# A change to a kernel

A Trainium2 kernel in Tile for eight cores. Each change is traced through the code before it is run; then its result is given, and at the end why.

## The inputs

From the reference program:

~~~python
kernel_name = 'mk_macaron_d1_jaxref_r8_9150ee'
~~~

The reference program's inputs, by name, type and shape, before any split over the cores:

~~~text
L0_attn_x: bfloat16 [1, 2048, 128]
L0_attn_Wd_q_w: bfloat16 [128, 64]
L0_attn_Wd_q_b: bfloat16 [64]
L0_attn_Wu_q_w: bfloat16 [64, 128]
L0_attn_Wu_q_b: bfloat16 [128]
L0_attn_Wq_r_w: bfloat16 [64, 128]
L0_attn_Wq_r_b: bfloat16 [128]
L0_attn_Wk_r_w: bfloat16 [128, 128]
L0_attn_Wk_r_b: bfloat16 [128]
L0_attn_Wd_kv_w: bfloat16 [128, 64]
L0_attn_Wd_kv_b: bfloat16 [64]
L0_attn_Wu_k_w: bfloat16 [64, 128]
L0_attn_Wu_k_b: bfloat16 [128]
L0_attn_Wu_v_w: bfloat16 [64, 128]
L0_attn_Wu_v_b: bfloat16 [128]
L0_attn_Wo_w: bfloat16 [128, 128]
L0_attn_Wo_b: bfloat16 [128]
L0_ffn_Wr: bfloat16 [128, 9]
L0_ffn_Wg: bfloat16 [9, 128, 352]
L0_ffn_Wu: bfloat16 [9, 128, 352]
L0_ffn_Wd: bfloat16 [9, 352, 128]
~~~

## The kernel

This version passes the check below.

~~~python
import numpy as np
import concourse.bass as bass
from concourse import mybir
F32 = mybir.dt.float32
F16 = mybir.dt.float16
BF16 = mybir.dt.bfloat16
U32 = mybir.dt.uint32
AF = mybir.ActivationFunctionType
ALU = mybir.AluOpType
PSUM = bass.MemoryType.PSUM
R = 8
P = 128
D = 128
NCH = 2
E = 9
I = 352
H = 16
HD = 8
VW = 9 * H
KVW = P + VW
HSC = 2.0 ** -8
CWS = 0.5 / HSC
ISC = 1.0 / 12.0
GRP = [list(range(R))]
def input_shard_spec():
    return {"L0_attn_x": (None, ("core_a", "core_b", "hbm"), None)}
def _rope_table():
    ids = np.arange(64, dtype=np.float32)
    theta = (np.float32(10000.0) ** (np.float32(-2.0) * ids)) / np.float32(64)
    pos = (
        256 * np.arange(R)[:, None, None]
        + 2 * np.arange(P)[None, None, :]
        + np.arange(NCH)[None, :, None]
    ).astype(np.float32)
    ang = pos[..., None] * theta.astype(np.float32)
    c = np.repeat(np.cos(ang), 2, axis=-1)
    s = np.repeat(np.sin(ang), 2, axis=-1)
    t = np.stack([c, s], axis=2).astype(np.float32)
    return np.ascontiguousarray(t.transpose(4, 0, 1, 2, 3))
def _const_table():
    t = np.zeros((P, 2 * P + H + E), np.float32)
    t[:, 0:P] = np.eye(P)
    for i in range(64):
        t[2 * i + 1, P + 2 * i] = -1.0
        t[2 * i, P + 2 * i + 1] = 1.0
    for p in range(P):
        t[p, 2 * P + p // HD] = 1.0
    t[:, 2 * P + H :] = np.arange(E)
    return t
class Group:
    def __init__(self, idx, k, p0, n):
        self.idx, self.k, self.p0, self.n = idx, k, p0, n
def kernel(tc, ins, outs):
    nc = tc.nc
    g = {k.replace("L0_", ""): v for k, v in ins.items()}
    out = outs[0]
    rope_d = nc.inline_tensor(_rope_table(), name="rope_tab")
    const_d = nc.inline_tensor(_const_table(), name="const_tab")
    pid = nc.sync.partition_id()
    PE, POOL = mybir.EngineType.PE, mybir.EngineType.Pool
    groups = [Group(0, 0, 0, 128), Group(1, 1, 0, 64), Group(2, 1, 64, 64)]
    with (
        tc.sbuf_pool(name="const", bufs=1) as cp,
        tc.sbuf_pool(name="work", bufs=1) as wp,
        tc.tile_pool(name="psc", bufs=2, space=PSUM) as sp,
        tc.tile_pool(name="pso", bufs=1, space=PSUM) as op,
        tc.tile_pool(name="pp", bufs=1, space=PSUM) as pp,
        tc.tile_pool(name="prp", bufs=4) as prp,
        tc.tile_pool(name="hp", bufs=6) as hp,
    ):
        neghalf = cp.tile([P, 1], F32, name="neghalf")
        warm = cp.tile([P, 1], F32, name="warm")
        zeros = cp.tile([P, 512], F16, name="zeros")
        nc.vector.memset(zeros[:], 0.0)
        x_bf = cp.tile([P, NCH, D], BF16, name="x_bf")
        cst = cp.tile([P, 2 * P + H + E], F32, name="cst")
        ident, swp = cst[:, 0:P], cst[:, P : 2 * P]
        mask16, iota = cst[:, 2 * P : 2 * P + H], cst[:, 2 * P + H :]
        wr_bf = cp.tile([P, E], BF16, name="wr_bf")
        wr = cp.tile([P, E], F32, name="wr")
        wg = cp.tile([P, E, I], BF16, name="wg")
        wu = cp.tile([P, E, I], BF16, name="wu")
        wd = cp.tile([P, E, 3, D], BF16, name="wd")
        rope = cp.tile([P, NCH, 2, P], F32, name="rope")
        wdq = cp.tile([P, 2, 64], BF16, name="wdq")
        wq2 = cp.tile([64, 2, P], BF16, name="wq2")
        wkv2 = cp.tile([64, 2, P], BF16, name="wkv2")
        wkr = cp.tile([P, P], BF16, name="wkr")
        wo = cp.tile([P, P], BF16, name="wo")
        woeo = cp.tile([64, 2, P], BF16, name="woeo")
        bd = cp.tile([64, 2], BF16, name="bd")
        brow = cp.tile([1, 6, P], BF16, name="brow")
        x0 = cp.tile([P, NCH, D], F32, name="x0")
        kv = [cp.tile([P, KVW], F16, name=f"kv{k}") for k in range(NCH)]
        kva = [cp.tile([P, R, KVW], F16, name=f"kva{k}") for k in range(NCH)]
        maskc = cp.tile([P, H, P], F16, name="maskc")
        one1 = cp.tile([1, P], BF16, name="one1")
        nc.sync.dma_start(out=x_bf[:], in_=g["attn_x"][0].rearrange("(p k) d -> p k d", k=NCH))
        nc.scalar.dma_start(out=cst[:], in_=const_d[:, :])
        nc.scalar.dma_start(out=wkv2[:, 0], in_=g["attn_Wu_k_w"][:, :])
        nc.scalar.dma_start(out=wkv2[:, 1], in_=g["attn_Wu_v_w"][:, :])
        for a, b in ((0, 2), (2, 5), (5, 9)):
            nc.sync.dma_start(out=wg[:, a:b], in_=g["ffn_Wg"][a:b].rearrange("e h i -> h e i"))
            nc.sync.dma_start(out=wu[:, a:b], in_=g["ffn_Wu"][a:b].rearrange("e h i -> h e i"))
            nc.sync.dma_start(
                out=wd[:, a:b, 0:2], in_=g["ffn_Wd"][a:b, 0:256, :].rearrange("e (p k) d -> p e k d", k=2)
            )
            nc.sync.dma_start(out=wd[32:128, a:b, 2], in_=g["ffn_Wd"][a:b, 256:352, :].rearrange("e p d -> p e d"))
        nc.sync.dma_start(out=rope[:], in_=rope_d[:, bass.ds(pid, 1)].rearrange("f r k c p -> f (r k) c p"))
        nc.sync.dma_start(out=bd[:, 0:1], in_=g["attn_Wd_q_b"].rearrange("(p o) -> p o", o=1))
        nc.sync.dma_start(out=bd[:, 1:2], in_=g["attn_Wd_kv_b"].rearrange("(p o) -> p o", o=1))
        for par in range(2):
            nc.sync.dma_start(
                out=woeo[:, par],
                in_=g["attn_Wo_w"].rearrange("(i par d) o -> par i d o", par=2, d=HD)[par],
            )
        def layernorm(x, xn, n, tag):
            st = wp.tile([P, 6], F32, name=f"st{tag}")
            mv = wp.tile([P, 2], F32, name=f"mv{tag}")
            nc.vector.bn_stats(out=st[0:n], in_=x)
            nc.vector.bn_aggr(out=mv[0:n], in_=st[0:n])
            ve = wp.tile([P, 1], F32, name=f"ve{tag}")
            nc.vector.tensor_scalar_add(ve[0:n], mv[0:n, 1:2], 1e-5)
            rs = wp.tile([P, 1], F32, name=f"rs{tag}")
            nc.gpsimd.tensor_tensor(out=rs[0:n], in0=ve[0:n], in1=neghalf[0:n], op=ALU.pow)
            nc.vector.tensor_scalar(
                out=xn, in0=x, scalar1=mv[0:n, 0:1], scalar2=rs[0:n], op0=ALU.subtract, op1=ALU.mult
            )
        def router(xnT32, cw, n, tag):
            lg = pp.tile([P, E], F32, name="lg", tag="misc")
            nc.tensor.matmul(lg[0:n], lhsT=xnT32, rhs=wr[:], start=True, stop=True)
            mx = wp.tile([P, 8], F32, name=f"mx{tag}")
            nc.vector.max(out=mx[0:n], in_=lg[0:n])
            d = wp.tile([P, 1], F32, name=f"d{tag}")
            nc.vector.tensor_sub(d[0:n], mx[0:n, 0:1], mx[0:n, 1:2])
            th = wp.tile([P, 1], F32, name=f"th{tag}")
            nc.scalar.activation(out=th[0:n], in_=d[0:n], func=AF.Tanh, scale=0.5)
            ix = wp.tile([P, 8], U32, name=f"ix{tag}")
            nc.vector.max_index(out=ix[0:n], in_max=mx[0:n], in_values=lg[0:n])
            ixf = wp.tile([P, 2], F32, name=f"ixf{tag}")
            nc.vector.tensor_copy(ixf[0:n], ix[0:n, 0:2])
            w = wp.tile([P, 2], F32, name=f"w{tag}")
            for j, s in ((0, 0.5), (1, -0.5)):
                nc.vector.tensor_scalar(
                    out=w[0:n, j : j + 1], in0=th[0:n], scalar1=s * CWS, scalar2=0.5 * CWS, op0=ALU.mult, op1=ALU.add
                )
            c2 = wp.tile([P, 2, E], F32, name=f"c2{tag}")
            for j in range(2):
                nc.vector.tensor_scalar(
                    out=c2[0:n, j], in0=iota[0:n], scalar1=ixf[0:n, j : j + 1], scalar2=w[0:n, j : j + 1],
                    op0=ALU.is_equal, op1=ALU.mult,
                )
            nc.vector.tensor_add(cw, c2[0:n, 0], c2[0:n, 1])
        def transposes(xn, xnT32, xnT16, n):
            tp = pp.tile([P, P], F32, name="tp", tag="misc")
            nc.tensor.transpose(tp[:, 0:n], xn, ident[0:n, 0:n])
            nc.vector.tensor_copy(xnT16, tp[:, 0:n])
            if xnT32 is not None:
                nc.scalar.copy(xnT32, tp[:, 0:n])
        def ffn(gu, yt, rhs, cw, x, acc, last, n, silu):
            per = 512 // n
            items = [(e, kk) for e in range(E) for kk in range(3)]
            hid = {}
            def group(its):
                w = len(its) * n
                gp, up = gu()
                for s, (e, kk) in enumerate(its):
                    for wt, dst in ((wg, gp), (wu, up)):
                        lhs = wt[:, e, kk:256:2] if kk < 2 else wt[:, e, 224:352]
                        nc.tensor.matmul(dst[:, s * n : (s + 1) * n], lhsT=lhs, rhs=rhs, start=True, stop=True)
                    if s % max(1, P // n):
                        yield
                    elif n == P:
                        yield
                h = hp.tile([P, 512], F16, name="h", tag="h")
                sl = hp.tile([P, 512], F32, name="sl", tag="sl")
                if silu:
                    nc.scalar.activation(out=sl[:, 0:w], in_=gp[:, 0:w], func=AF.Silu)
                    sc = HSC
                else:
                    th = hp.tile([P, 512], F32, name="th", tag="th")
                    nc.scalar.activation(out=th[:, 0:w], in_=gp[:, 0:w], func=AF.Tanh, scale=0.5)
                    nc.vector.scalar_tensor_tensor(
                        out=sl[:, 0:w], in0=th[:, 0:w], scalar=1.0, in1=gp[:, 0:w], op0=ALU.add, op1=ALU.mult
                    )
                    sc = 0.5 * HSC
                nc.vector.scalar_tensor_tensor(
                    out=h[:, 0:w], in0=up[:, 0:w], scalar=sc, in1=sl[:, 0:w], op0=ALU.mult, op1=ALU.mult
                )
                for s, it in enumerate(its):
                    hid[it] = (h, s * n)
            def down(e):
                y = yt()
                for kk in range(3):
                    h, off = hid[(e, kk)]
                    nc.tensor.matmul(y[0:n], lhsT=h[:, off : off + n], rhs=wd[:, e, kk], start=kk == 0, stop=kk == 2)
                nc.vector.scalar_tensor_tensor(
                    out=last if e == E - 1 else acc, in0=y[0:n], scalar=cw[:, e : e + 1], in1=x if e == 0 else acc,
                    op0=ALU.mult, op1=ALU.add,
                )
            done, ready = 0, 0
            for i in range(0, 27, per):
                its = items[i : i + per]
                yield from group(its)
                while done < ready:
                    down(done)
                    done += 1
                    yield
                ready = (i + len(its)) // 3
            while done < E:
                down(done)
                done += 1
                yield
        def run(gen, n=None):
            for i, _ in enumerate(gen):
                if n is not None and i + 1 >= n:
                    return
        def weave(main, filler, n):
            for _ in main:
                run(filler, n)
        xn = cp.tile([P, NCH, D], F32, name="xn")
        xnT32 = cp.tile([P, NCH, P], F32, name="xnT32")
        xnT16 = cp.tile([P, NCH, P], F16, name="xnT16")
        cw = cp.tile([P, NCH, E], F32, name="cw")
        x1 = cp.tile([P, NCH, D], F32, name="x1")
        x1n = cp.tile([P, NCH, D], F32, name="x1n")
        x1nT = cp.tile([P, NCH, P], F16, name="x1nT")
        x1b = cp.tile([P, NCH, D], F32, name="x1b")
        q16 = cp.tile([P, NCH, P], F16, name="q16")
        for G in groups:
            i, n = G.idx, G.n
            G.qm = cp.tile([P, H, n], F16, name=f"qm{i}")
            G.x2 = cp.tile([P, D], F32, name=f"x2_{i}")
            G.x3 = cp.tile([P, D], F32, name=f"x3_{i}")
            G.xn = cp.tile([P, D], F32, name=f"xn_{i}")
            G.xnT32 = cp.tile([P, n], F32, name=f"xnT32_{i}")
            G.xnT16 = cp.tile([P, n], F16, name=f"xnT16_{i}")
            G.cw = cp.tile([P, E], F32, name=f"cw_{i}")
            G.xo = cp.tile([n, D], BF16, name=f"xo_{i}")
            G.every = cp.tile([n, R, D], BF16, name=f"every_{i}")
            if G.p0:
                G.x1t = cp.tile([n, D], F32, name=f"x1t_{i}")
                G.x1b = G.x1t[:]
            else:
                G.x1b = x1b[0:n, G.k]
        wq_all = cp.tile([P, 3, P], F16, name="wq_all")
        wk_all = cp.tile([P, 3, P], F16, name="wk_all")
        wv = cp.tile([P, P], F16, name="wv")
        bcol = cp.tile([P, 5], F32, name="bcol")
        bsw = cp.tile([P, 2], F32, name="bsw")
        bvo_bc = cp.tile([P, P], F32, name="bvo_bc")
        ident16 = cp.tile([P, P], F16, name="ident16")
        identb = cp.tile([P, P], BF16, name="identb")
        def swap_cols(dst, src):
            d2 = dst.rearrange("p (i two) -> p i two", two=2)
            s2 = src.rearrange("p (i two) -> p i two", two=2)
            nc.gpsimd.tensor_scalar_mul(d2[:, :, 0], s2[:, :, 1], -1.0)
            nc.gpsimd.tensor_copy(d2[:, :, 1], s2[:, :, 0])
        def fold():
            tq = pp.tile([64, 2, P], BF16, name="tq", tag="misc")
            nc.tensor.transpose(tq[:, 0], wdq[:, 0], identb[:])
            nc.tensor.transpose(tq[:, 1], wdq[:, 1], identb[:])
            wdT = cp.tile([64, 2, P], BF16, name="wdT")
            nc.scalar.copy(wdT[:], tq[:])
            yield
            f2 = pp.tile([P, 2, P], F32, name="f2", tag="misc")
            nc.tensor.matmul(f2[:].rearrange("p a b -> p (a b)"), lhsT=wdT[:, 1], rhs=wkv2[:].rearrange("p a b -> p (a b)"), start=True, stop=True)
            nc.scalar.copy(wk_all[:, 0], f2[:, 0])
            nc.scalar.copy(wv[:], f2[:, 1])
            nc.gpsimd.tensor_copy(wk_all[:, 1], wkr[:])
            swap_cols(wk_all[:, 2], wk_all[:, 1])
            yield
            f1 = pp.tile([P, 2, P], F32, name="f1", tag="misc")
            nc.tensor.matmul(f1[:].rearrange("p a b -> p (a b)"), lhsT=wdT[:, 0], rhs=wq2[:].rearrange("p a b -> p (a b)"), start=True, stop=True)
            nc.scalar.copy(wq_all[:, 0:2], f1[:])
            swap_cols(wq_all[:, 2], wq_all[:, 1])
            yield
            b1 = pp.tile([P, 5], F32, name="b1", tag="misc")
            for n, (wt, bc) in enumerate(((wq2[:, 0], 0), (wq2[:, 1], 0), (wkv2[:, 0], 1), (None, 0), (wkv2[:, 1], 1))):
                if wt is not None:
                    nc.tensor.matmul(b1[:, n : n + 1], lhsT=wt, rhs=bd[:, bc : bc + 1], start=True, stop=False)
                nc.tensor.matmul(b1[:, n : n + 1], lhsT=brow[:, n], rhs=one1[:, 0:1], start=wt is None, stop=True)
            nc.scalar.copy(bcol[:], b1[:])
            yield
            b2 = pp.tile([P, 2], F32, name="b2", tag="misc")
            nc.tensor.matmul(b2[:], lhsT=swp, rhs=bcol[:, 1:4:2], start=True, stop=True)
            nc.scalar.copy(bsw[:], b2[:])
            bv = cp.tile([P, 1], F16, name="bv")
            nc.gpsimd.tensor_copy(bv[:], bcol[:, 4:5])
            yield
            b3 = pp.tile([P, P], F32, name="b3", tag="misc")
            nc.tensor.matmul(b3[:], lhsT=bv[:].to_broadcast([P, P]), rhs=wo[:], start=True, stop=False)
            nc.tensor.matmul(b3[:], lhsT=one1[:], rhs=brow[:, 5], start=False, stop=True)
            nc.scalar.copy(bvo_bc[:], b3[:])
            yield
        def rot(wall, bc, bs, k, dst):
            ps = pp.tile([P, 3, P], F32, name="qk", tag="misc")
            for i in range(3):
                nc.tensor.matmul(ps[:, i], lhsT=wall[:, i], rhs=x1nT[:, k], start=True, stop=True)
            t1 = hp.tile([P, P], F32, name="t1", tag="t1")
            t2 = hp.tile([P, P], F32, name="t2", tag="t2")
            nc.vector.scalar_tensor_tensor(out=t1[:], in0=ps[:, 1], scalar=bcol[:, bc + 1 : bc + 2], in1=rope[:, k, 0], op0=ALU.add, op1=ALU.mult)
            nc.vector.scalar_tensor_tensor(out=t2[:], in0=ps[:, 2], scalar=bsw[:, bs : bs + 1], in1=rope[:, k, 1], op0=ALU.add, op1=ALU.mult)
            nc.vector.tensor_add(t1[:], t1[:], t2[:])
            nc.vector.scalar_tensor_tensor(out=dst, in0=ps[:, 0], scalar=bcol[:, bc : bc + 1], in1=t1[:], op0=ALU.add, op1=ALU.add)
        def qkv(cc, k):
            layernorm(x1[:, k], x1n[:, k], P, f"b{k}")
            yield
            transposes(x1n[:, k], None, x1nT[:, k], P)
            yield
            rot(wk_all, 2, 1, k, kv[k][:, 0:P])
            yield
            vp = pp.tile([P, P], F32, name="vp", tag="misc")
            nc.tensor.matmul(vp[:], lhsT=x1nT[:, k], rhs=wv[:], start=True, stop=True)
            nc.scalar.copy(
                kv[k][:, P:KVW].rearrange("p (h d) -> p h d", d=9)[:, :, 0:8], vp[:].rearrange("p (h d) -> p h d", d=8)
            )
            inc = cc.remote_dma_broadcast_einops(
                kva[k][:], kv[k][:], remote_sem=cc.sems[k], repeat="R p f -> S p R f"
            )
            cc.wait_inc(cc.sems[k], inc, acquire=[kva[k][:]])
            yield
            rot(wq_all, 0, 0, k, q16[:, k])
            for G in groups:
                if G.k == k:
                    hh = 1024 // G.n
                    for a in range(0, H, hh):
                        nc.vector.tensor_tensor(
                            out=G.qm[:, a : a + hh],
                            in0=q16[:, k, G.p0 : G.p0 + G.n].unsqueeze(1).to_broadcast([P, hh, G.n]),
                            in1=maskc[:, a : a + hh, 0 : G.n], op=ALU.mult,
                        )
            nc.gpsimd.tensor_add(x1b[:, k], x1[:, k], bvo_bc[:])
            for G in groups:
                if G.k == k and G.p0:
                    nc.sync.dma_start(out=G.x1t[:], in_=x1b[G.p0 : G.p0 + G.n, k])
            yield
        def attend(G, filler):
            n = G.n
            nh = 1024 // n
            steps = [(kc, r, h0) for kc in range(NCH) for r in range(R) for h0 in range(0, H, nh)]
            G.O = op.tile([P, VW], F32, name=f"O{G.idx}", tag="O")
            pend = []
            def scores(kc, r, h0):
                sc = sp.tile([P, 2, 512], F32, name="sc", tag="sc")
                for jj in range(2):
                    a = h0 + jj * nh // 2
                    nc.tensor.matmul(
                        sc[:, jj], lhsT=kva[kc][:, r, 0:P],
                        rhs=G.qm[:, a : a + nh // 2].rearrange("p c t -> p (c t)"), start=True, stop=True,
                    )
                pr = prp.tile([P, 1024], BF16, name="pr", tag="pr")
                nc.scalar.activation(out=pr[:], in_=sc[:].rearrange("p a b -> p (a b)"), func=AF.Exp, scale=ISC)
                return pr
            def values(i, pr):
                kc, r, h0 = steps[i]
                m = P // n
                for s in range(8):
                    c0 = 9 * (h0 + m * s)
                    nc.tensor.matmul(
                        G.O[:, c0 : c0 + 9 * m], lhsT=pr[:, s * P : (s + 1) * P], rhs=kva[kc][:, r, P + c0 : P + c0 + 9 * m],
                        start=i == 0 and s == 0, stop=i >= len(steps) - 2, skip_group_check=True,
                    )
            for i in range(len(steps) + 2):
                if i < len(steps):
                    pend.append(scores(*steps[i]))
                if i >= 2:
                    values(i - 2, pend.pop(0))
                filler(i)
        def finish(G):
            n, i, m = G.n, G.idx, P // G.n
            Ov = G.O[:].rearrange("p (i j d) -> p i j d", j=m, d=9)
            rc = wp.tile([P, H // m, 1], F32, name=f"rc{i}")
            at = wp.tile([P, H // m, HD], F16, name=f"at{i}")
            for j in range(m):
                rows = slice(j * n, (j + 1) * n)
                nc.vector.reciprocal(rc[rows], Ov[rows, :, j, 8:9])
                nc.vector.tensor_tensor(
                    out=at[rows], in0=Ov[rows, :, j, 0:8], in1=rc[rows].to_broadcast([n, H // m, HD]), op=ALU.mult
                )
            f = P // m
            tp = pp.tile([P, P], F16, name="atp", tag="misc")
            nc.tensor.transpose(tp[0:f], at[:].rearrange("p h d -> p (h d)"), ident16[:])
            aT = wp.tile([P, P], F16, name=f"aT{i}")
            nc.vector.tensor_copy(aT[0:f], tp[0:f])
            yield
            yo = pp.tile([P, P], F32, name="yo", tag="misc")
            for j in range(m):
                nc.tensor.matmul(
                    yo[0:n], lhsT=aT[0:f, j * n : (j + 1) * n], rhs=wo[:] if m == 1 else woeo[:, j],
                    start=j == 0, stop=j == m - 1,
                )
            nc.vector.tensor_add(G.x2[0:n], G.x1b, yo[0:n])
            layernorm(G.x2[0:n], G.xn[0:n], n, f"c{i}")
            yield
            transposes(G.xn[0:n], G.xnT32[:], G.xnT16[:], n)
            yield
            router(G.xnT32[:], G.cw[0:n], n, f"c{i}")
            yield
        def ffn2(G, gu, yt, silu):
            n = G.n
            return ffn(gu, yt, G.xnT16[:], G.cw[0:n], G.x2[0:n], G.x3[0:n], G.xo[:], n, silu)
        def send(cc, G, sem):
            inc = cc.remote_dma_broadcast_einops(G.every[:], G.xo[:], remote_sem=sem, repeat="R p f -> S p R f")
            cc.wait_inc(sem, inc, acquire=[G.every[:]])
            nc.sync.dma_start(
                out=out[0].rearrange("(r p k) d -> k p r d", r=R, k=NCH)[G.k, G.p0 : G.p0 + G.n], in_=G.every[:]
            )
        def gu_wide():
            t = sp.tile([P, 2, 512], F32, name="guw", tag="sc")
            return t[:, 0], t[:, 1]
        def gu_narrow():
            a = pp.tile([P, 512], F32, name="gp", tag="g")
            b = pp.tile([P, 512], F32, name="up", tag="u")
            return a[:], b[:]
        def y_alt(*tags):
            c = [0]
            def f():
                c[0] += 1
                tag = tags[c[0] % len(tags)]
                y = (op if tag == "O" else pp).tile([P, P], F32, name="y", tag=tag)
                return y[:]
            return f
        shared = [kva[0][:], kva[1][:]] + [G.every[:] for G in groups]
        with (
            tc.manual_schedule(engines={PE}),
            tc.collective(replica_groups=GRP, shared_outs=shared, sems=5) as cc,
        ):
            with tc.manual_schedule(engines={POOL}):
                nc.gpsimd.memset(neghalf[:], -0.5)
                nc.gpsimd.memset(warm[:], 0.0)
                nc.gpsimd.dma_start(out=wr_bf[:], in_=g["ffn_Wr"][:, :])
                nc.gpsimd.dma_start(out=wdq[:, 0], in_=g["attn_Wd_q_w"][:, :])
                nc.gpsimd.dma_start(out=wdq[:, 1], in_=g["attn_Wd_kv_w"][:, :])
                warm2 = cp.tile([P, 1], F32, name="warm2")
                nc.scalar.activation(out=warm2[:], in_=warm[:], func=AF.Silu)
                for k in range(NCH):
                    nc.vector.tensor_copy(x0[:, k], x_bf[:, k])
                for k in range(NCH):
                    layernorm(x0[:, k], xn[:, k], P, f"a{k}")
                nc.gpsimd.dma_start(out=wkr[:], in_=g["attn_Wk_r_w"][:, :])
                nc.gpsimd.dma_start(out=wq2[:, 0], in_=g["attn_Wu_q_w"][:, :])
                nc.gpsimd.dma_start(out=wq2[:, 1], in_=g["attn_Wq_r_w"][:, :])
                nc.gpsimd.memset(wd[0:32, :, 2], 0.0)
                nc.gpsimd.memset(one1[:], 1.0)
                for n, k in enumerate(("Wu_q_b", "Wq_r_b", "Wu_k_b", "Wk_r_b", "Wu_v_b", "Wo_b")):
                    nc.gpsimd.dma_start(out=brow[:, n], in_=g["attn_" + k].rearrange("(o p) -> o p", o=1))
                nc.gpsimd.dma_start(out=wo[:], in_=g["attn_Wo_w"][:, :])
                for k in range(NCH):
                    nc.gpsimd.memset(kv[k][:], 1.0)
                nc.gpsimd.tensor_copy(maskc[:], mask16.unsqueeze(2).to_broadcast([P, H, P]))
            for i in range(8):
                wps = sp.tile([P, 2, 512], F32, name="wps", tag="sc")
                nc.tensor.matmul(wps[:, 0], lhsT=zeros[:, 0:P], rhs=zeros[:], start=True, stop=True)
            nc.scalar.copy(identb[:], ident)
            nc.scalar.copy(wr[:], wr_bf[:])
            transposes(xn[:, 0], xnT32[:, 0], xnT16[:, 0], P)
            fA = ffn(gu_wide, y_alt("O", "g", "u"), xnT16[:, 0], cw[:, 0], x0[:, 0], x1[:, 0], x1[:, 0], P, True)
            run(fA, 4)
            router(xnT32[:, 0], cw[:, 0], P, "a0")
            run(fA, 4)
            transposes(xn[:, 1], xnT32[:, 1], xnT16[:, 1], P)
            nc.scalar.copy(ident16[:], ident)
            run(fA, 4)
            router(xnT32[:, 1], cw[:, 1], P, "a1")
            run(fA, 12)
            weave(fold(), fA, 2)
            run(fA)
            fB = ffn(gu_wide, y_alt("g", "u"), xnT16[:, 1], cw[:, 1], x0[:, 1], x1[:, 1], x1[:, 1], P, True)
            run(fB, 4)
            with tc.high_priority(offset=400):
                qA = qkv(cc, 0)
                next(qA)
            weave(qA, fB, 5)
            run(fB)
            qB = qkv(cc, 1)
            def fill0(i):
                if i in (2, 4, 6, 7, 8):
                    next(qB, None)
            attend(groups[0], fill0)
            fin0 = finish(groups[0])
            f20 = ffn2(groups[0], gu_narrow, y_alt("misc"), False)
            def fill1(i):
                if next(fin0, True) is not None and i >= 8:
                    run(f20, 2)
            attend(groups[1], fill1)
            fin1 = finish(groups[1])
            f21 = ffn2(groups[1], gu_narrow, y_alt("misc"), False)
            sent = [False]
            def fill2(i):
                if next(f20, 1) is None:
                    next(f20, 1)
                elif next(fin1, 1) is not None and i >= 8:
                    run(f21, 2)
            attend(groups[2], fill2)
            run(f20)
            run(fin1)
            run(f21)
            run(finish(groups[2]))
            send(cc, groups[0], cc.sems[2])
            send(cc, groups[1], cc.sems[3])
            run(ffn2(groups[2], gu_wide, y_alt("g", "u"), True))
            send(cc, groups[2], cc.sems[4])
~~~

## The check

Each version is built for the chip and then run in the instruction-level simulator with its race detector on. The run must end, and the outputs must be finite and agree with the reference within bounds. A version can fail by a data race, a semaphore race, a deadlock, NaN or inf, wrong values, a read of memory that it has not written, or a refusal by the build. The simulator fills memory that was never written with NaN and refuses most reads of bytes that still belong to an earlier tile. Tile gives a tile its slot at its first write; tiles of one tag take their slots in the order in which the code first writes them, while other ready work may be reordered; a deadlock over slots is found when the kernel is built.

## Change 1, to the kernel above

~~~diff
--- before.py
+++ after.py
@@ -157,8 +157,8 @@
             nc.vector.tensor_copy(xnT16, tp[:, 0:n])
             if xnT32 is not None:
                 nc.scalar.copy(xnT32, tp[:, 0:n])
-        def ffn(gu, yt, rhs, cw, x, acc, last, n, silu):
-            per = 512 // n
+        def ffn(gu, yt, rhs, cw, x, acc, last, n, silu, bank=512, tag="a"):
+            per = bank // n
             items = [(e, kk) for e in range(E) for kk in range(3)]
             hid = {}
             def group(its):
@@ -172,7 +172,7 @@
                         yield
                     elif n == P:
                         yield
-                h = hp.tile([P, 512], F16, name="h", tag="h")
+                h = hp.tile([P, bank], F16, name="h", tag=f"h{tag}")
                 sl = hp.tile([P, 512], F32, name="sl", tag="sl")
                 if silu:
                     nc.scalar.activation(out=sl[:, 0:w], in_=gp[:, 0:w], func=AF.Silu)
@@ -399,7 +399,7 @@
             yield
         def ffn2(G, gu, yt, silu):
             n = G.n
-            return ffn(gu, yt, G.xnT16[:], G.cw[0:n], G.x2[0:n], G.x3[0:n], G.xo[:], n, silu)
+            return ffn(gu, yt, G.xnT16[:], G.cw[0:n], G.x2[0:n], G.x3[0:n], G.xo[:], n, silu, 512 if silu else 256, G.idx)
         def send(cc, G, sem):
             inc = cc.remote_dma_broadcast_einops(G.every[:], G.xo[:], remote_sem=sem, repeat="R p f -> S p R f")
             cc.wait_inc(sem, inc, acquire=[G.every[:]])
@@ -409,10 +409,11 @@
         def gu_wide():
             t = sp.tile([P, 2, 512], F32, name="guw", tag="sc")
             return t[:, 0], t[:, 1]
+        narrow = [0]
         def gu_narrow():
-            a = pp.tile([P, 512], F32, name="gp", tag="g")
-            b = pp.tile([P, 512], F32, name="up", tag="u")
-            return a[:], b[:]
+            t = pp.tile([P, 2, 256], F32, name="gun", tag=("g", "u")[narrow[0] % 2])
+            narrow[0] += 1
+            return t[:, 0], t[:, 1]
         def y_alt(*tags):
             c = [0]
             def f():
@@ -423,7 +424,6 @@
             return f
         shared = [kva[0][:], kva[1][:]] + [G.every[:] for G in groups]
         with (
-            tc.manual_schedule(engines={PE}),
             tc.collective(replica_groups=GRP, shared_outs=shared, sems=5) as cc,
         ):
             with tc.manual_schedule(engines={POOL}):
@@ -449,30 +449,31 @@
                 for k in range(NCH):
                     nc.gpsimd.memset(kv[k][:], 1.0)
                 nc.gpsimd.tensor_copy(maskc[:], mask16.unsqueeze(2).to_broadcast([P, H, P]))
-            for i in range(8):
-                wps = sp.tile([P, 2, 512], F32, name="wps", tag="sc")
-                nc.tensor.matmul(wps[:, 0], lhsT=zeros[:, 0:P], rhs=zeros[:], start=True, stop=True)
-            nc.scalar.copy(identb[:], ident)
-            nc.scalar.copy(wr[:], wr_bf[:])
-            transposes(xn[:, 0], xnT32[:, 0], xnT16[:, 0], P)
-            fA = ffn(gu_wide, y_alt("O", "g", "u"), xnT16[:, 0], cw[:, 0], x0[:, 0], x1[:, 0], x1[:, 0], P, True)
-            run(fA, 4)
-            router(xnT32[:, 0], cw[:, 0], P, "a0")
-            run(fA, 4)
-            transposes(xn[:, 1], xnT32[:, 1], xnT16[:, 1], P)
-            nc.scalar.copy(ident16[:], ident)
-            run(fA, 4)
-            router(xnT32[:, 1], cw[:, 1], P, "a1")
-            run(fA, 12)
-            weave(fold(), fA, 2)
-            run(fA)
-            fB = ffn(gu_wide, y_alt("g", "u"), xnT16[:, 1], cw[:, 1], x0[:, 1], x1[:, 1], x1[:, 1], P, True)
-            run(fB, 4)
-            with tc.high_priority(offset=400):
-                qA = qkv(cc, 0)
-                next(qA)
-            weave(qA, fB, 5)
-            run(fB)
+            with tc.manual_schedule(engines={PE}):
+                for i in range(8):
+                    wps = sp.tile([P, 2, 512], F32, name="wps", tag="sc")
+                    nc.tensor.matmul(wps[:, 0], lhsT=zeros[:, 0:P], rhs=zeros[:], start=True, stop=True)
+                nc.scalar.copy(identb[:], ident)
+                nc.scalar.copy(wr[:], wr_bf[:])
+                transposes(xn[:, 0], xnT32[:, 0], xnT16[:, 0], P)
+                fA = ffn(gu_wide, y_alt("O", "g", "u"), xnT16[:, 0], cw[:, 0], x0[:, 0], x1[:, 0], x1[:, 0], P, True)
+                run(fA, 4)
+                router(xnT32[:, 0], cw[:, 0], P, "a0")
+                run(fA, 4)
+                transposes(xn[:, 1], xnT32[:, 1], xnT16[:, 1], P)
+                nc.scalar.copy(ident16[:], ident)
+                run(fA, 4)
+                router(xnT32[:, 1], cw[:, 1], P, "a1")
+                run(fA, 12)
+                weave(fold(), fA, 2)
+                run(fA)
+                fB = ffn(gu_wide, y_alt("g", "u"), xnT16[:, 1], cw[:, 1], x0[:, 1], x1[:, 1], x1[:, 1], P, True)
+                run(fB, 4)
+                with tc.high_priority(offset=400):
+                    qA = qkv(cc, 0)
+                    next(qA)
+                weave(qA, fB, 5)
+                run(fB)
             qB = qkv(cc, 1)
             def fill0(i):
                 if i in (2, 4, 6, 7, 8):
@@ -481,16 +482,21 @@
             fin0 = finish(groups[0])
             f20 = ffn2(groups[0], gu_narrow, y_alt("misc"), False)
             def fill1(i):
-                if next(fin0, True) is not None and i >= 8:
+                if i < 4:
+                    next(fin0, None)
+                elif i >= 6:
                     run(f20, 2)
             attend(groups[1], fill1)
             fin1 = finish(groups[1])
             f21 = ffn2(groups[1], gu_narrow, y_alt("misc"), False)
             sent = [False]
             def fill2(i):
-                if next(f20, 1) is None:
-                    next(f20, 1)
-                elif next(fin1, 1) is not None and i >= 8:
+                if i < 4:
+                    next(fin1, None)
+                    run(f20, 2)
+                elif i == 4:
+                    run(f20)
+                elif i >= 6:
                     run(f21, 2)
             attend(groups[2], fill2)
             run(f20)
~~~

### Trace

1. The hunks, in order:
   - `ffn` gains `bank=512, tag="a"`, so `per = bank // n`.
   - `h` becomes `[P, bank]` F16 with tag `f"h{tag}"`. `sl` and `th` keep their tags.
   - `ffn2` passes 512 or 256 and `G.idx`.
   - `gu_narrow` returns the two halves of one `[P, 2, 256]` F32 tile, with pp tags "g" and "u" in turn.
   - `tc.manual_schedule(engines={PE})` leaves the outer `with` and wraps only the code from the warm-up to `run(fB)`.
   - `fill1` and `fill2` get new step numbers.

2. Shapes in the narrow path.
   - Group 0: n=128, per=256//128=2, so 14 trips (13 of two items, the last of one) and w=256 or 128.
   - Group 1: n=64, per=4, so 7 trips (six of four, the last of three) and w=256 or 192.
   - The largest `dst[:, s * n : (s + 1) * n]` is 128:256 or 192:256, inside the half. `h[:, off : off + n]` stays inside 256.
   - Group 2 takes silu, bank 512, per=8, w=512, with `gu_wide` halves of 512. All fit.

3. PSUM space. `gun` is 2×256×4 = 2048 bytes, exactly one bank. psc holds 2 slots of two banks, pso one, and pp one each for misc, g and u: 4+1+3 = 8 banks. No tag grew past its bank.

4. Gate and up now share a bank. Does a `start=True` matmul for `up` destroy `gp`? The Trainium skill's PSUM page says that `first_mm` clears the bits of the whole bank but not the data. Every matmul here has `start=True, stop=True` on its own columns, so no later addition needs a cleared bit. The values of `gp` survive.

5. Does sharing the bank make PE collide with a reader? Tanh reads `gp[:, 0:w]`, then VectorE reads `gp`, then `up`. All belong to one tile, and Tile serializes two engines that touch one bank of a tensor. VectorE's first instruction also needs `th`. Each of its instructions has only one PSUM input: first `gp` with `th`, then `up` with `sl`. The next trip writes the other tag's bank. Ordered.

6. Can the slots of g and u lock up? f20 makes tiles g,u,g,u,… and reads each at the end of its own trip, before the next is first written. A yield may leave a half-filled `gun`, so a second user of g or u could intrude. f21 starts only at `elif i >= 6` of `fill2`, after `elif i == 4: run(f20)` has drained f20. The last FFN, with `y_alt("g", "u")`, follows `run(f21)`. No interleaving on these tags.

7. The misc tag has one slot. `fill2` mixes fin1 and f20 for i=0..3. Inside finish, `atp` is written and copied before its yield; `yo` is written and added before its yield; transposes and router complete likewise. `down` has no yield within. So each misc tile is read before the next is first written in code order.

8. h slots. For f20, e=0 uses items 0..2, in trips 0 and 1; after trip 1 `ready`=4//3=1, and `down(0)` comes after trip 2's writes. At most about four h tiles are live out of 6. Group 1 makes 7 tiles; its downs lag one trip, so about three are live. Group 2 makes 4. The growth is 6×512 for h0, 6×512 for h1 and 6×1024 for h2, about 12 KiB. All the tiles (weights near 20 KiB, kva 8.5, group tiles about 22 and hp about 48 among them) sum to roughly 135 KiB against about 208. It fits.

9. Schedule of `fill1`. attend(1) has nh=16, 16 steps and 18 trips.
   - i=0..3 advance fin0 through its four yields: aT, layernorm, transposes, router. All of `xnT16` and `cw` of group 0 are written by i=3.
   - i=6..17 advance f20 by 24 yields. Its total is 27 + 9 = 36.
   - `fill2` adds 8 more at i=0..3 and the rest at i=4, so `xo` of group 0 is complete.

10. `fill2` for fin1: i=0..3 finish all four yields, so group 1's `xnT16` and `cw` precede f21 at i=6. f21 has 13 + 9 = 22 yields, and 12 trips of two cover them. `run(fin1)` and `run(f21)` afterwards find nothing left. No operand is read before its writer.

11. The O slot. `G.O` of group 1 is first written by `values(0)` at i=2, after `scores(2)`; fin0's first step, which reads O0, runs in `fill1(0)`. The same holds for fin1 and O2. The reads precede the reuse in code order, and the slot release waits for them. Closed.

12. PE is now freely ordered in the attention. O has one start, `start=i == 0 and s == 0`; can an s=1 matmul of step 0 overtake it? It would lose its contribution when the bits clear. The s=0 matmul is the tile's first write and takes the slot. Its operands, `pr` and `kva[kc]`, are those of s=1, so nothing makes s=1 ready sooner, and its place in the code is earlier. Tile also gives two TensorE instructions in one bank queue order, from its bank-level tracking. Later steps add onto the same columns and are chained by those writes. The start stays first.

13. Other accumulations: `y` over kk and `yo` over j rewrite the same region, so they are ordered by overlap. `rot` for qB uses three closed matmuls in separate columns; their order is immaterial.

14. Could the loose PE deadlock? Tiles of "sc", "misc", "O", "g" and "u" are taken in code order, and steps 6, 7 and 11 show for "misc", "O", "g" and "u" that code order itself always frees a slot first. Reordering of ready work cannot invert that. fA, fB, fold and qA all finish inside the manual block; qB starts outside it.

15. Remote arrival. kva is written once per chunk, and `acquire=[kva[k][:]]` names what the reader waits for; attend reaches kc=1 at step 16, after `fill0(8)` ends qB. Which engine holds `wait_inc` is not printed. The sends and sems 0..4 are unchanged.

16. Weighing: no certain fault emerged. The riskiest new access is the O accumulation with PE unpinned, closed by the first-write slot and same-bank queue order; the shared `gun` bank is next, closed by each matmul's own start and stop. The forecast is a pass, with some doubt left for the scheduler's freedom around the remote waits.

Verdict before the run: it passes the check (chance of passing: 77 in 100).

### Result

The version passed the check.

## Why change 1 passed

A near version deadlocked:

~~~text
concourse.bass_interp.DeadlockException: Deadlock detected!
Tile gun_1756 (needed by I-1757, InstMatmult from kernel.py::170) is waiting for a slot of tag 'g' of pool 'pp' (bufs=1); all of that tag's slots are held by gun_1707.
Tile gun_1843 (needed by I-1844, InstMatmult from kernel.py::170) is waiting for a slot of tag 'u' of pool 'pp' (bufs=1); all of that tag's slots are held by gun_1805.
If the tiles on a line above must be live at the same time, raise bufs= for their tag or give some of them another tag.
Core 0, ins I-1758, InstMatmult from kernel.py::170 deadlocked waiting for instruction I-1757, InstMatmult from kernel.py::170 to start in instruction I-1758
[cut]
~~~

From that version to this one:

~~~diff
--- before.py
+++ after.py
@@ -158,5 +158,5 @@
             if xnT32 is not None:
                 nc.scalar.copy(xnT32, tp[:, 0:n])
-        def ffn(gu, yt, rhs, cw, x, acc, last, n, silu, bank=512):
+        def ffn(gu, yt, rhs, cw, x, acc, last, n, silu, bank=512, tag="a"):
             per = bank // n
             items = [(e, kk) for e in range(E) for kk in range(3)]
@@ -173,5 +173,5 @@
                     elif n == P:
                         yield
-                h = hp.tile([P, 512], F16, name="h", tag="h")
+                h = hp.tile([P, bank], F16, name="h", tag=f"h{tag}")
                 sl = hp.tile([P, 512], F32, name="sl", tag="sl")
                 if silu:
@@ -400,5 +400,5 @@
         def ffn2(G, gu, yt, silu):
             n = G.n
-            return ffn(gu, yt, G.xnT16[:], G.cw[0:n], G.x2[0:n], G.x3[0:n], G.xo[:], n, silu, 512 if silu else 256)
+            return ffn(gu, yt, G.xnT16[:], G.cw[0:n], G.x2[0:n], G.x3[0:n], G.xo[:], n, silu, 512 if silu else 256, G.idx)
         def send(cc, G, sem):
             inc = cc.remote_dma_broadcast_einops(G.every[:], G.xo[:], remote_sem=sem, repeat="R p f -> S p R f")
@@ -492,9 +492,11 @@
             sent = [False]
             def fill2(i):
-                run(f20, 1)
                 if i < 4:
                     next(fin1, None)
+                    run(f20, 2)
+                elif i == 4:
+                    run(f20)
                 elif i >= 6:
-                    run(f21, 4)
+                    run(f21, 2)
             attend(groups[2], fill2)
             run(f20)
~~~

The place most likely to break is the single slot each of tags 'g' and 'u', because f20 and f21 draw `gun` tiles from one counter and a generator can pause with a tile written but not yet read. The passing `fill2` keeps them apart: `elif i == 4: run(f20)` exhausts f20 before `elif i >= 6` starts f21.

In the near version `run(f20, 1)` ran on every step, with `run(f21, 4)` beside it from i=6 (trips are counted from zero). Counting by hand, fill1 leaves f20 at yield 24. At i=7 it opens trip 12 on 'g', and at i=8 it pauses with that tile's Tanh not yet emitted. In the same step f21 opens its trip 3, also on 'g', and emits its own Tanh. The shared `th` tag is first written in code order, so f20's Tanh waits behind f21's, which waits for the slot f20 holds.

The message gives the same form, `gun_1756` waiting for 'g' held by `gun_1707`. The ids match the hand count. At one id per tile and per instruction, counting on from `gun_1707` as f20's trip 12 puts f21's trip 3 at 1756. It puts f21's trip 4 and f20's trip 13, both on 'u', at 1805 and 1843, as printed. Slot order is Tile's stated rule; bufs=1 comes from the code. The per-group `h` tags alone would still leave `th` and `sl` shared (not run).

The trace in hindsight. Step 6 decided it: it saw that a yield can leave a half-filled `gun` and closed this with the drain at i == 4. It did not trace the shared `th` and `sl` order that makes such an overlap fatal. One sentence of step 12 is false for group 0: "Later steps add onto the same columns". There nh=8, so the steps with h0=8 write columns 72 to 143, which step 0 never writes, and only queue order keeps them behind the start. It holds for groups 1 and 2, where nh=16. Step 15 left open which engine holds `wait_inc`; by default none does, and later accesses to the acquired buffer on this core wait. The pass settles the build-time doubts of steps 6, 7, 11 and 14, and step 8's space estimate. Step 12's order under unpinned PE came through the simulator's checks; that settles nothing about the chip.

To carry over. When two generators draw tiles from the same single-slot tags, check at every yield whether one can pause before emitting its tile's reader while the other takes that tag, and whether the readers' output tags fix the opposite order.
